# A change to a kernel

A Trainium2 kernel in Tile. Each change is traced through the code before it is run; then its result is given, and at the end why.

## The inputs

The reference program's inputs, by name, type and shape:

~~~text
x: float32 [16, 1024, 256]
adj: int32 [1024, 1024]
L0_gnn_mlp1_w: float32 [256, 512]
L0_gnn_mlp1_b: float32 [512]
L0_gnn_mlp2_w: float32 [512, 256]
L0_gnn_mlp2_b: float32 [256]
L0_gnn_W_fc: float32 [512, 512]
L0_gnn_a_fc: float32 [1024, 1]
L0_gnn_W_hand: float32 [256, 256]
L0_gnn_a_hand: float32 [512, 1]
L1_gnn_W: float32 [256, 256]
L1_gnn_a: float32 [512, 1]
~~~

## The kernel

This version passes the check below. Parts that the changes do not touch are left out, as marked.

~~~python
from contextlib import ExitStack
import concourse.bass as bass
import concourse.tile as tile
from concourse import mybir
from concourse._compat import with_exitstack
from concourse.masks import make_identity
F32 = mybir.dt.float32
BF16 = mybir.dt.bfloat16
I32 = mybir.dt.int32
U8 = mybir.dt.uint8
AF = mybir.ActivationFunctionType
OP = mybir.AluOpType
AX = mybir.AxisListType
PSUM = bass.MemoryType.PSUM
P = 128
HALF = 512
BIG = 1.0e30
EPS = 1e-5
SLOPE_A = 0.2
SLOPE_B = 0.01
from functools import partial
# ... lines 22 to 25 left out
def fast_path(ctx: ExitStack, tc: tile.TileContext, alarm, x, adj, w1, b1, w2, b2, w_fc, a_fc,
              w_hand, a_hand, w_l1, a_l1, out):
    nc = tc.nc
    NB, N, F = x.shape
    H = w1.shape[1]
    NT = N // P
    FC = F // P
    HC = H // P
    NH = N // HALF
    TH = HALF // P
    R = H + 2
    K = H + 1
    const = ctx.enter_context(tc.tile_pool(name="const", bufs=1))
    big = ctx.enter_context(tc.tile_pool(name="big", bufs=1))
    work = ctx.enter_context(tc.tile_pool(name="work", bufs=2))
    small = ctx.enter_context(tc.tile_pool(name="small", bufs=3))
    psum = ctx.enter_context(tc.tile_pool(name="psum", bufs=1, space=PSUM))
    dram = ctx.enter_context(tc.tile_pool(name="dram", bufs=1, space=bass.MemoryType.DRAM))
    def mm_psum(name):
        return psum.tile([P, HALF], F32, tag="mm", name=name, bufs=4)
    def tr_psum(name):
        return psum.tile([P, HALF], F32, tag="tr", name=name, bufs=2)
    def bc_psum(name):
        return psum.tile([P, NH * HALF], F32, tag="bc", name=name, bufs=1)
    def load_x(b, name):
        xt = big.tile([P, NT, F], F32, tag="x", name=f"{name}_{b}", bufs=3)
        nc.sync.dma_start(xt, x[b].rearrange("(t p) f -> p t f", p=P))
        return xt
    x_first = load_x(0, "xn")
    ident = const.tile([P, P], F32, name="ident")
    make_identity(nc, ident)
    ident16 = const.tile([P, P], BF16, name="ident16")
    nc.vector.tensor_copy(ident16, ident)
# ... lines 59 to 64 left out
    nc.gpsimd.affine_select(out=upto, in_=upto, pattern=[[1, P]], compare_op=OP.is_ge, fill=0.0,
                            base=0, channel_multiplier=-1)
    after = const.tile([P, P], F32, name="after")
    nc.vector.tensor_scalar(after, upto, -1.0, 1.0, op0=OP.mult, op1=OP.add)
    w1_sb = const.tile([P, FC, H], F32, name="w1_sb")
    nc.sync.dma_start(w1_sb, w1.rearrange("(c p) h -> p c h", p=P))
    b1_sb = const.tile([P, HC], F32, name="b1_sb")
    nc.sync.dma_start(b1_sb, b1.rearrange("(c p) -> p c", p=P))
    b2_sb = const.tile([P, FC], F32, name="b2_sb")
# ... lines 74 to 76 left out
    def attention_weight(src, vec, kc, fo, parts, name):
        per = fo // parts
        extra = 2 // parts
        lo = 0 if parts == 2 else extra
        t = const.tile([P, kc, parts, per + extra], F32, name=name)
        for g in range(parts):
            nc.sync.dma_start(
                t[:, :, g, lo:lo + per],
# ... lines 85 to 87 left out
        for s in range(2):
            col = t[:, :, s, per] if parts == 2 else t[:, :, 0, s]
            for c in range(kc):
                acc = small.tile([P, 2], F32, tag="wacc", name="wacc")
                for g in range(parts):
                    junk = work.tile([P, HALF], F32, tag="e1", name="wjunk")
                    nc.vector.scalar_tensor_tensor(
                        junk[:, :per], t[:, c, g, lo:lo + per], 1.0,
                        a_bc[:, s, g * per:(g + 1) * per], op0=OP.mult, op1=OP.mult,
# ... lines 97 to 102 left out
    wfc_sb = attention_weight(w_fc, a_fc, HC, H, 2, "wfc_sb")
    w2_sb = const.tile([P, HC, F], F32, name="w2_sb")
    nc.sync.dma_start(w2_sb, w2.rearrange("(c p) o -> p c o", p=P))
    wh_sb = attention_weight(w_hand, a_hand, FC, F, 1, "wh_sb")
    wl_sb = attention_weight(w_l1, a_l1, FC, F, 1, "wl_sb")
    ones = const.tile([P, 1], F32, name="ones")
    nc.vector.memset(ones, 1.0)
    b2_less = const.tile([P, FC], F32, name="b2_less")
    for c in range(FC):
        ps = tr_psum(f"b2_ps_{c}")
        for kc in range(HC):
            nc.tensor.matmul(ps[:, 0:1], lhsT=w2_sb[:, kc, c * P:(c + 1) * P], rhs=ones,
                             start=(kc == 0), stop=(kc == HC - 1))
# ... lines 116 to 119 left out
    zero = work.tile([1, K], F32, tag="carry", name="zero", bufs=2)
# ... lines 121 to 128 left out
    def build_masks(t):
        a_t = work.tile([P, N], I32, tag="rows", name=f"adj_{t}")
        nc.sync.dma_start(a_t, adj[t * P:(t + 1) * P, :])
        valid = work.tile([P, N], BF16, tag="e1", name=f"valid_{t}")
# ... lines 133 to 136 left out
        nc.vector.tensor_scalar(low[:, 1:2], low[:, 1:2], 0.5, None, op0=OP.subtract)
# ... lines 138 to 142 left out
        pt = psum.tile([P, NT, P], BF16, tag="tr", name=f"mask_ps_{t}", bufs=2)
        for j in range(NT):
            nc.tensor.transpose(pt[:, j, :], valid[:, j * P:(j + 1) * P], ident16)
        nc.scalar.copy(edge[:, :, t * P:(t + 1) * P], pt)
    table = []
    scatter_steps = []
    PAIR = 2 * P
    NQ = N // PAIR
    ATT = 8
    def at(lo, hi, steps):
        for i, step in enumerate(steps):
            table.append((lo + (hi - lo) * i / len(steps), len(table), step))
    def wait_for(later, earlier, reason):
        tc.add_manual_dep(later.ins, earlier.ins.name,
                          mybir.DependencyInfo(mybir.DependencyClass.Sync,
                                               mybir.DependencyReason.DATA), reason=reason)
    def cols(t2d, first=0, n=None):
        n = t2d.shape[1] if n is None else n
        return [t2d[:, first + u:first + u + 1] for u in range(n)]
    def row_broadcast(dst, col):
        for u in range(len(col)):
            nc.tensor.transpose(dst[:, u * P:(u + 1) * P], col[u].to_broadcast([P, P]), ident)
    class Norm:
# ... lines 166 to 171 stand in the diff
                                     name=f"mv{self.name}")
                self.rstd = small.tile([P, NT], F32, tag="rstd", name=f"rstd{self.name}")
            st = small.tile([P, nc.vector.BN_STATS_DIM], F32, tag="stats", name="stats")
            nc.vector.bn_stats(st, self.get_x()[:, t, :])
            nc.vector.bn_aggr(self.mv[:, t, :], st)
        def root(self, h):
# ... lines 178 to 203 stand in the diff
        return range(h * TH, (h + 1) * TH)
    class Masked:
        def __init__(self, get_hT, w_sb, slope, b, which):
            self.get_hT, self.w_sb, self.slope, self.name = get_hT, w_sb, slope, f"{which}_{b}"
            self.hm = None
            self.att = {}
            self.out = {}
        def project(self, t):
            if self.hm is None:
                self.hm = big.tile([P, NT, 2 + F + 1], F32, tag="hm", name=f"hm{self.name}",
                                   bufs=2)
                nc.gpsimd.memset(self.hm[:, :, 2 + F:], 1.0)
            ps = mm_psum(f"p{self.name}_{t}")
            hT = self.get_hT()
            for c in range(FC):
                nc.tensor.matmul(ps[:, :2 + F], lhsT=hT[:, c, t * P:(t + 1) * P],
                                 rhs=self.w_sb[:, c, 0, :], start=(c == 0), stop=(c == FC - 1))
            nc.scalar.copy(self.hm[:, t, :2 + F], ps[:, :2 + F])
        def extremes(self):
            f2 = self.hm[:, :, 1]
            self.ext = small.tile([P, 2], F32, tag="ext", name=f"ext{self.name}")
            nc.vector.tensor_reduce(self.ext[:, 0:1], f2, AX.X, OP.max)
            nc.vector.tensor_reduce(self.ext[:, 1:2], f2, AX.X, OP.min)
        def vectors(self):
# ... lines 228 to 236 left out
            nc.vector.tensor_scalar(top[:, 2:3], top[:, 0:1], slope - 1.0, None, op0=OP.mult)
            nc.vector.tensor_scalar(top[:, 3:4], top[:, 0:1], -slope, None, op0=OP.mult)
            nc.vector.scalar_tensor_tensor(trouble[:, 1:2], top[:, 0:1], top[:, 1:2],
                                           trouble[:, 1:2], op0=OP.subtract, op1=OP.max)
            self.qwd = qwd = small.tile([P, 3, NT], F32, tag="qwd", name=f"qwd{self.name}")
            nc.scalar.activation(qwd[:, 0, :], g, AF.Exp, scale=slope - 1.0)
            nc.scalar.activation(qwd[:, 1, :], f2, AF.Exp, bias=top[:, 2:3], scale=1.0 - slope)
            nc.scalar.activation(qwd[:, 2, :], f2, AF.Exp, bias=top[:, 3:4], scale=slope)
            nc.vector.tensor_scalar_max(qwd[:, 1, :], qwd[:, 1, :], W_MIN)
            nc.vector.tensor_scalar_max(qwd[:, 2, :], qwd[:, 2, :], D_MIN)
        def row(self):
            rows_ps = bc_psum(f"rowsps{self.name}")
            row_broadcast(rows_ps, cols(self.qwd[:, 0, :]))
            self.rows = work.tile([P, N], F32, tag="rows", name=f"rows{self.name}")
            nc.scalar.copy(self.rows, rows_ps)
        def scale(self, j):
            nc.scalar.activation(self.hm[:, j, 2:], self.hm[:, j, 2:], AF.Copy,
                                 scale=self.qwd[:, 2, j:j + 1])
        def weight(self, q, j):
            a_t = big.tile([P, PAIR], F32, tag="att", name=f"att{self.name}_{q}_{j}", bufs=ATT)
            nc.vector.scalar_tensor_tensor(a_t, self.rows[:, q * PAIR:(q + 1) * PAIR],
                                           self.qwd[:, 1, j:j + 1],
                                           edge[:, j, q * PAIR:(q + 1) * PAIR], op0=OP.max,
                                           op1=OP.mult)
            self.att[q, j] = a_t
        def product(self, q, j):
            for t in (2 * q, 2 * q + 1):
                if j == 0:
                    self.out[t] = mm_psum(f"o{self.name}_{t}")
                nc.tensor.matmul(self.out[t][:, :F + 1],
                                 lhsT=self.att[q, j][:, (t % 2) * P:(t % 2 + 1) * P],
                                 rhs=self.hm[:, j, 2:], start=(j == 0), stop=(j == NT - 1))
    class Gnn0(Masked):
        def finish(self, t, o_nat):
            ps, name = self.out[t], f"{self.name}_{t}"
            rec = small.tile([P, 1], F32, tag="rec1", name=f"rec{name}")
            nc.vector.reciprocal(rec, ps[:, F:F + 1])
            e = self.e = work.tile([P, F], F32, tag="e2", name=f"e{name}")
            nc.vector.tensor_scalar(e, ps[:, :F], rec, 0.0, op0=OP.mult, op1=OP.min)
            pos = work.tile([P, F], F32, tag="e1", name=f"pos{name}")
            nc.scalar.activation(pos, ps[:, :F], AF.Relu, scale=rec)
            nc.scalar.activation(e, e, AF.Exp)
            nc.scalar.activation(e, e, AF.Exp, bias=neg1)
            nc.gpsimd.tensor_add(pos, pos, o_nat[:, t, :])
            nc.gpsimd.tensor_add(e, e, pos)
            self.out[t] = e
        def update(self, t, xt):
# ... lines 284 to 296 stand in the diff
    class Dense:
        def __init__(self, b):
            self.b = b
            self.resT = self.h_nat = self.oT = self.o_nat = None
            self.hps = {}
            self.writers, self.readers = [], []
            self.parts = {}
            self.got = {}
        def mlp1(self, h, c, hT):
            if self.resT is None:
                self.resT = big.tile([P, HC, N], F32, tag="resT", name=f"resT_{self.b}", bufs=2)
            ps = mm_psum(f"m1_{self.b}_{h}_{c}")
            for kc in range(FC):
                nc.tensor.matmul(ps, lhsT=w1_sb[:, kc, c * P:(c + 1) * P],
                                 rhs=hT[:, kc, h * HALF:(h + 1) * HALF],
                                 start=(kc == 0), stop=(kc == FC - 1))
            nc.scalar.activation(self.resT[:, c, h * HALF:(h + 1) * HALF], ps, AF.Relu,
                                 bias=b1_sb[:, c:c + 1])
        def project(self, t, g):
            if self.h_nat is None:
                self.h_nat = big.tile([P, NT, 2, F + 1], F32, tag="seq", name=f"hnat_{self.b}",
                                      bufs=2)
                self.fs = small.tile([P, 2, NT], F32, tag="fs", name=f"fs_{self.b}")
            ps = mm_psum(f"h_{self.b}_{t}_{g}")
            for kc in range(HC):
                nc.tensor.matmul(ps[:, :F + 1], lhsT=self.resT[:, kc, t * P:(t + 1) * P],
                                 rhs=wfc_sb[:, kc, g, :], start=(kc == 0), stop=(kc == HC - 1))
# ... lines 324 to 327 left out
        def row(self):
# ... lines 329 to 334 left out
            self.r2 = work.tile([P, N], F32, tag="rows", name=f"r2_{b}")
# ... lines 336 to 340 left out
            nc.vector.tensor_scalar(self.top[:, 1:2], self.top[:, 0:1], -1.0, None, op0=OP.mult)
            nc.vector.tensor_scalar(self.top[:, 2:3], self.top[:, 0:1], -SLOPE_A, None,
                                    op0=OP.mult)
            self.ranks = small.tile([P, 3, NT], F32, tag="rank", name=f"rank_{b}")
            nc.gpsimd.memset(self.ranks[:, 0, :], 0.0)
            self.place = small.tile([P, NT], I32, tag="place", name=f"place_{b}")
        def rank(self, t):
            r2, rank = self.r2, self.ranks
            s = self.fs[:, 1, t:t + 1]
            junk = work.tile([P, N], U8, tag="junk", name=f"junk_{self.b}_{t}", bufs=1)
            if t:
                nc.vector.tensor_scalar(junk[:, :t * P], r2[:, :t * P], s, None, op0=OP.is_le,
                                        op1=OP.add, accum_out=rank[:, 0, t:t + 1])
            nc.vector.tensor_scalar(junk[:, t * P:], r2[:, t * P:], s, None, op0=OP.is_lt,
                                    op1=OP.add, accum_out=rank[:, 1, t:t + 1])
            nc.vector.scalar_tensor_tensor(junk[:, t * P:(t + 1) * P], r2[:, t * P:(t + 1) * P], s,
                                           after, op0=OP.is_equal, op1=OP.mult,
                                           accum_out=rank[:, 2, t:t + 1])
            nc.vector.scalar_tensor_tensor(self.place[:, t:t + 1], rank[:, 0, t:t + 1],
                                           rank[:, 1, t:t + 1], rank[:, 2, t:t + 1], op0=OP.add,
                                           op1=OP.add)
        def scatter(self, t):
# ... lines 363 to 366 left out
            if self.b >= 2:
                for reader in dense[self.b - 2].readers:
                    wait_for(made, reader, "the buffer is read")
            for other in self.writers:
                tc.declare_no_dep(made.ins, other.ins, query=mybir.DependencyQuery.ANY_SYNC,
                                  reason="distinct rows")
            self.writers.append(made)
        def query(self):
# ... lines 375 to 377 left out
            nc.scalar.activation(self.q, self.q, AF.Exp, scale=SLOPE_A - 1.0)
            self.signs = small.tile([P, NT], F32, tag="signs", name=f"signs_{self.b}")
        def sign(self, t):
            junk = work.tile([P, N], mybir.dt.int8, tag="junk2", name=f"junk2_{self.b}_{t}",
# ... lines 382 to 384 left out
        def count(self):
            self.k = k = small.tile([P, 2, NT], I32, tag="k", name=f"k_{self.b}")
            nc.vector.tensor_scalar(k[:, 0, :], self.signs, -0.5, N / 2, op0=OP.mult, op1=OP.add)
            nc.vector.tensor_scalar(k[:, 1, :], k[:, 0, :], 3, None, op0=OP.arith_shift_right)
        def read_sorted(self):
            self.xs = big.tile([P, NT, R], F32, tag="seq", name=f"xs_{self.b}", bufs=2)
            rows = sorted_d[self.b % 2].rearrange("(p r) f -> p r f", p=P)
            for h in range(2):
                reader = nc.sync.dma_start(self.xs[:, half(h)], rows[:, half(h)])
# ... lines 394 to 396 left out
        def sums_begin(self):
# ... lines 398 to 400 left out
            self.all_t = work.tile([P, K], F32, tag="part", name=f"all_{b}")
            nc.gpsimd.memset(self.tt[:, 0, :], 0.0)
        def sums_weights(self, h):
            f2 = self.xs[:, half(h), K]
            nc.scalar.activation(self.bd[:, 1, half(h)], f2, AF.Exp, bias=self.top[:, 2:3],
                                 scale=SLOPE_A)
            nc.scalar.activation(self.bd[:, 0, half(h)], f2, AF.Exp, bias=self.top[:, 1:2],
                                 scale=1.0)
        def sum_before(self, r):
            xs, bd, tt = self.xs, self.bd, self.tt
            if r == 0:
                nc.vector.tensor_scalar(tt[:, 1, :], xs[:, 0, :K], bd[:, 1, 0:1], None, op0=OP.mult)
            else:
                nc.vector.scalar_tensor_tensor(tt[:, r + 1, :] if r + 1 < NT else self.all_t,
                                               xs[:, r, :K], bd[:, 1, r:r + 1], tt[:, r, :],
                                               op0=OP.mult, op1=OP.add)
        def write_before(self):
            nc.sync.dma_start(fine_d[self.b % 2][:N, :K].rearrange("(p r) f -> p r f", p=P),
                              self.tt)
        def sum_behind(self, r):
            xs, bd = self.xs, self.bd
            if r == NT - 1:
                nc.vector.tensor_scalar(xs[:, r, :K], xs[:, r, :K], bd[:, 0, r:r + 1], None,
                                        op0=OP.mult)
            else:
                nc.vector.scalar_tensor_tensor(xs[:, r, :K], xs[:, r, :K], bd[:, 0, r:r + 1],
                                               xs[:, r + 1, :K], op0=OP.mult, op1=OP.add)
        def write_behind(self):
            nc.sync.dma_start(fine_d[self.b % 2][:N, K:].rearrange("(p r) f -> p r f", p=P),
                              self.xs[:, :, :K])
        def carry(self, s):
            lhsT, total = ((upto, self.all_t), (after, self.xs[:, 0, :]))[s]
            carry = work.tile([P, K], F32, tag="carry", name=f"carry_{self.b}_{s}", bufs=2)
            for lo, n in ((0, F + 1), (F + 1, F)):
                ps = mm_psum(f"carry_{self.b}_{s}_{lo}")
                nc.tensor.matmul(ps[:, :n], lhsT=lhsT, rhs=total[:, lo:lo + n], start=True,
                                 stop=True)
                nc.scalar.copy(carry[:, lo:lo + n], ps[:, :n])
            coarse = coarse_d[self.b % 2]
            nc.sync.dma_start(coarse[:P, K:] if s else coarse[1:P + 1, :K], carry)
        def gather(self, h, coarse, u):
            if h not in self.got:
                self.got[h] = big.tile([P, TH, 2 * K], F32, tag="seq", name=f"got_{self.b}_{h}",
                                       bufs=2)
            t = h * TH + u
# ... lines 446 to 450 left out
        def share(self, h):
            got = self.got[h]
            qh = self.q[:, h * TH:(h + 1) * TH]
            self.den = den = small.tile([P, 2, TH], F32, tag="den", name=f"den_{self.b}_{h}")
# ... lines 455 to 458 left out
        def mean(self, h, u):
            got, den, name = self.got[h], self.den, f"{self.b}_{h}_{u}"
            part = work.tile([P, K], F32, tag="part", name=f"part_{name}")
            nc.scalar.activation(part, got[:, u, :K], AF.Copy, scale=den[:, 1, u:u + 1])
            hp = self.hps[h, u] = work.tile([P, K], F32, tag="hp", name=f"hp_{name}", bufs=TH)
            nc.vector.scalar_tensor_tensor(hp, got[:, u, K:], den[:, 0, u:u + 1], part,
                                           op0=OP.mult, op1=OP.add)
        def merge(self, h, c):
            ps = tr_psum(f"hpT_{self.b}_{h}_{c}")
            lo = c * P + (c >= HC // 2)
            for u in range(TH):
                nc.tensor.transpose(ps[:, u * P:(u + 1) * P], self.hps[h, u][:, lo:lo + P], ident)
            e = work.tile([P, HALF], F32, tag="e2", name=f"e_{self.b}_{h}_{c}")
# ... lines 472 to 475 left out
        def merge_end(self, h, c):
            ps, e = self.parts.pop((h, c))
            dst = self.resT[:, c, h * HALF:(h + 1) * HALF]
            nc.vector.scalar_tensor_tensor(e, ps, 0.0, e, op0=OP.max, op1=OP.add)
            nc.gpsimd.tensor_add(dst, dst, e)
        def mlp2(self, h, c):
            if self.oT is None:
                self.oT = big.tile([P, FC, N], F32, tag="hT", name=f"oT_{self.b}", bufs=2)
            ps = mm_psum(f"m2_{self.b}_{h}_{c}")
            for kc in range(HC):
                nc.tensor.matmul(ps, lhsT=w2_sb[:, kc, c * P:(c + 1) * P],
                                 rhs=self.resT[:, kc, h * HALF:(h + 1) * HALF],
                                 start=(kc == 0), stop=(kc == HC - 1))
            nc.scalar.activation(self.oT[:, c, h * HALF:(h + 1) * HALF], ps, AF.Relu,
                                 bias=b2_less[:, c:c + 1])
        def natural(self, q):
            if self.o_nat is None:
                self.o_nat = big.tile([P, NT, F], F32, tag="onat", name=f"onat_{self.b}", bufs=1)
            ps = tr_psum(f"on_{self.b}_{q}")
            for u in range(2):
                for c in range(FC):
                    t = 2 * q + u
                    nc.tensor.transpose(ps[:, u * F + c * P:u * F + (c + 1) * P],
# ... lines 499 to 505 stand in the diff
    def load_first(b):
        xn[b] = load_x(b, "xn")
    def load_again(b):
        xs[b] = load_x(b, "x")
    for b in range(NB):
        dense[b] = Dense(b)
        norm1[b] = Norm(lambda b=b: xn[b], b, 0)
        norm2[b] = Norm(lambda b=b: xs[b], b, 1)
        gnn0[b] = Gnn0(lambda b=b: dense[b].oT, wh_sb, SLOPE_A, b, "a")
        gnn1[b] = Gnn1(lambda b=b: norm2[b].hT, wl_sb, SLOPE_B, b, "b")
    def each(f, *ranges):
        out = [()]
        for r in ranges:
            out = [o + (i,) for o in out for i in r]
# ... lines 520 to 574 stand in the diff
        m, n = gnn0[b], norm2[b]
        at(t0 + 1.9, t0 + 1.9, [m.vectors])
        at(t0 + 6, t0 + 6, [m.row])
        at(t0 + 6.5, t0 + 12, each(m.scale, range(NT)))
        weights(m, 0, t0 + 8, t0 + 13)
        at(t0 + 3, t0 + 3, [partial(load_again, b)])
        at(t0 + 4, t0 + 15, each(dense[b].natural, range(NT // 2)))
        at(t0 + 17, t0 + 45, each(m.product, range(NQ), range(NT)))
        for q in range(1, NQ):
            weights(m, q, t0 + 11.5 + 7 * q, t0 + 18 + 7 * q)
        for t in range(NT):
            lo = t0 + 24.2 + 7 * (t // 2) + 0.6 * (t % 2)
            at(lo, lo, [lambda t=t: m.finish(t, dense[b].o_nat)])
            at(lo + 3.6, lo + 3.6, [lambda t=t: m.update(t, xs[b])])
            at(lo + 7, lo + 7, [partial(n.stats, t)])
        for h in range(NH):
# ... lines 591 to 629 stand in the diff
        masked_first(base, b)
        second_norm(base, b)
        masked_second(base + PERIOD, b)
        if b + 1 < NB:
            dense_begin(base, b + 1)
# ... lines 635 to 645 stand in the diff
    with tc.manual_schedule(engines={engine.PE, engine.DVE, engine.Activation, engine.SP}):
        for _, _, step in sorted(table, key=lambda entry: entry[:2]):
            traced = nc.cur_bb.bb.instructions
            n = len(traced)
            step()
            is_scatter = getattr(step, "func", None) in scatter_steps
            for ins in traced[n:]:
                if ins.engine != engine.Pool:
                    continue
                before = [] if last is None else [last]
                if is_scatter:
                    scatters.append(ins)
                else:
                    before, scatters, last = before + scatters, [], ins
                for other in before:
                    tc.add_manual_dep(ins, other.name,
                                      mybir.DependencyInfo(mybir.DependencyClass.NoSync,
                                                           mybir.DependencyReason.DATA),
                                      reason="order of GpSimd")
    nc.vector.tensor_scalar(trouble[:, 1:2], trouble[:, 1:2], SPREAD, None, op0=OP.is_gt)
    nc.vector.tensor_max(trouble[:, 0:1], trouble[:, 0:1], trouble[:, 1:2])
    all_ps = tr_psum("all_ps")
    row_broadcast(all_ps[:, :P], [trouble[:, 0:1]])
# ... lines 669 to 671 left out
def general_path(ctx: ExitStack, tc: tile.TileContext, x, adj, w1, b1, w2, b2, w_fc, a_fc,
                  w_hand, a_hand, w_l1, a_l1, out):
    nc = tc.nc
    NB, N, F = x.shape
    H = w1.shape[1]
    NT = N // P
    FC = F // P
    HC = H // P
    NH = N // HALF
    TH = HALF // P
    const = ctx.enter_context(tc.tile_pool(name="const", bufs=1))
    big = ctx.enter_context(tc.tile_pool(name="big", bufs=1))
    work = ctx.enter_context(tc.tile_pool(name="work", bufs=2))
    small = ctx.enter_context(tc.tile_pool(name="small", bufs=3))
    psum = ctx.enter_context(tc.tile_pool(name="psum", bufs=1, space=PSUM))
    def mm_psum(name):
        return psum.tile([P, HALF], F32, tag="mm", name=name, bufs=4)
    def tr_psum(name):
        return psum.tile([P, HALF], F32, tag="tr", name=name, bufs=2)
    def bc_psum(name):
        return psum.tile([P, NH, HALF], F32, tag="bc", name=name, bufs=1)
    def load_x(b):
        xt = big.tile([P, NT, F], F32, tag="x", name=f"x_{b}", bufs=2)
        nc.sync.dma_start(xt, x[b].rearrange("(t p) f -> p t f", p=P))
        return xt
    x_next = load_x(0)
    ident = const.tile([P, P], F32, name="ident")
    make_identity(nc, ident)
    ident16 = const.tile([P, P], BF16, name="ident16")
    nc.vector.tensor_copy(ident16, ident)
# ... lines 702 to 707 left out
    w1_sb = const.tile([P, FC, H], F32, name="w1_sb")
    nc.sync.dma_start(w1_sb, w1.rearrange("(c p) h -> p c h", p=P))
    b1_sb = const.tile([P, HC], F32, name="b1_sb")
    nc.sync.dma_start(b1_sb, b1.rearrange("(c p) -> p c", p=P))
    b2_sb = const.tile([P, FC], F32, name="b2_sb")
# ... lines 713 to 715 left out
    def attention_weight(src, vec, kc, fo, parts, first, name):
# ... lines 717 to 724 left out
        for s in range(2):
            col = t[:, :, s, 0] if parts == 2 else t[:, :, 0, s]
            for c in range(kc):
                acc = small.tile([P, 2], F32, tag="wacc", name="wacc")
                for g in range(parts):
                    junk = work.tile([P, HALF], F32, tag="w", name="wjunk")
                    nc.vector.scalar_tensor_tensor(
                        junk[:, :per], t[:, c, g, first:], 1.0,
                        a_bc[:, s, g * per:(g + 1) * per], op0=OP.mult, op1=OP.mult,
# ... lines 734 to 739 left out
    wfc_sb = attention_weight(w_fc, a_fc, HC, H, 2, 1, "wfc_sb")
    w2_sb = const.tile([P, HC, F], F32, name="w2_sb")
    nc.sync.dma_start(w2_sb, w2.rearrange("(c p) o -> p c o", p=P))
    wh_sb = attention_weight(w_hand, a_hand, FC, F, 1, 2, "wh_sb")
    wl_sb = attention_weight(w_l1, a_l1, FC, F, 1, 2, "wl_sb")
# ... lines 745 to 747 left out
    def build_masks(t):
        for h in range(NH):
            a_t = work.tile([P, HALF], I32, tag="w", name="adj_t")
            nc.sync.dma_start(a_t, adj[t * P:(t + 1) * P, h * HALF:(h + 1) * HALF])
            for k, cmp in enumerate((OP.is_gt, OP.not_equal)):
                nc.vector.tensor_scalar(valid[k][:, t, h * HALF:(h + 1) * HALF], a_t, 0.0, None,
                                        op0=cmp)
        for k in range(2):
            some = small.tile([P, 1], F32, tag="some", name="some")
            nc.vector.tensor_reduce(some, valid[k][:, t, :], AX.X, OP.max)
            nc.vector.tensor_scalar(empty[k][:, t:t + 1], some, 1.0, BIG, op0=OP.subtract,
                                    op1=OP.mult)
            miss = work.tile([P, N], BF16, tag="e1", name="miss")
            nc.vector.tensor_scalar(miss, valid[k][:, t, :], 0.0, some, op0=OP.is_equal,
                                    op1=OP.mult)
            pt = psum.tile([P, NT, P], BF16, tag="tr", name="mask_ps", bufs=2)
# ... lines 764 to 766 left out
    def norm_transpose(xt, b, which):
        stats = small.tile([P, NT, nc.vector.BN_STATS_DIM], F32, tag="stats", name="stats")
        mv = small.tile([P, NT, nc.vector.BN_AGGR_DIM], F32, tag="mv", name="mv")
        for t in range(NT):
            nc.vector.bn_stats(stats[:, t, :], xt[:, t, :])
            nc.vector.bn_aggr(mv[:, t, :], stats[:, t, :])
        rstd = small.tile([P, NT], F32, tag="rstd", name="rstd")
        nc.gpsimd.tensor_scalar_add(rstd, mv[:, :, 1], EPS)
        nc.gpsimd.tensor_tensor(rstd, rstd, power, OP.pow)
        hT = big.tile([P, FC, N], F32, tag="hT", name=f"hT{which}_{b}", bufs=2)
        for h in range(NH):
            ps = [tr_psum(f"nt{which}_{b}_{h}_{c}") for c in range(FC)]
            for u in range(TH):
                t = h * TH + u
                hn = work.tile([P, F], F32, tag="hn", name=f"hn{which}_{b}_{t}")
                nc.vector.tensor_scalar(hn, xt[:, t, :], mv[:, t, 0:1], rstd[:, t:t + 1],
                                        op0=OP.subtract, op1=OP.mult)
                for c in range(FC):
                    nc.tensor.transpose(ps[c][:, u * P:(u + 1) * P], hn[:, c * P:(c + 1) * P], ident)
            for c in range(FC):
                nc.scalar.activation(hT[:, c, h * HALF:(h + 1) * HALF], ps[c], AF.Relu)
        return hT
    def row_broadcast(dst, col):
        for u in range(len(col)):
            nc.tensor.transpose(dst[:, u * P:(u + 1) * P], col[u].to_broadcast([P, P]), ident)
# ... lines 792 to 794 left out
    def dense_attention(h_nat, b, resT):
# ... lines 796 to 801 left out
        nc.vector.tensor_scalar(top[:, 1:2], top[:, 0:1], -1.0, None, op0=OP.mult)
        nc.vector.tensor_scalar(top[:, 2:3], top[:, 0:1], -SLOPE_A, None, op0=OP.mult)
        bd = small.tile([P, 2, NT], F32, tag="bd", name=f"bd_{b}")
        nc.scalar.activation(bd[:, 0, :], f2, AF.Exp, bias=top[:, 1:2], scale=1.0)
        nc.scalar.activation(bd[:, 1, :], f2, AF.Exp, bias=top[:, 2:3], scale=SLOPE_A)
# ... lines 807 to 809 left out
        nc.vector.scalar_tensor_tensor(m, s, SLOPE_A, s, op0=OP.mult, op1=OP.max)
        ac = small.tile([P, 2, NT], F32, tag="ac", name=f"ac_{b}")
        nc.vector.tensor_sub(ac[:, 0, :], s, m)
        nc.vector.scalar_tensor_tensor(ac[:, 1, :], s, SLOPE_A, m, op0=OP.mult, op1=OP.subtract)
        nc.scalar.activation(ac, ac, AF.Exp)
        for h in range(NH):
            rows_ps = bc_psum(f"rows_{b}_{h}")
            row_broadcast(rows_ps[:, 0, :], cols(ac[:, 0, :], h * TH, TH))
            row_broadcast(rows_ps[:, 1, :], cols(ac[:, 1, :], h * TH, TH))
            rows = work.tile([P, 2, HALF], F32, tag="rows", name=f"rowsd_{b}_{h}")
            nc.scalar.copy(rows, rows_ps)
            att = []
            part = work.tile([P, HALF], F32, tag="part", name=f"part_{b}_{h}", bufs=1)
            for j in range(NT):
                w = work.tile([P, HALF], F32, tag="w", name=f"wd_{b}_{h}_{j}")
                nc.scalar.activation(w, rows[:, 1, :], AF.Copy, scale=bd[:, 1, j:j + 1])
                a_t = big.tile([P, HALF], F32, tag="att", name=f"attd_{b}_{h}_{j}", bufs=16)
                nc.vector.scalar_tensor_tensor(a_t, rows[:, 0, :], bd[:, 0, j:j + 1], w,
                                               op0=OP.mult, op1=OP.max)
# ... lines 829 to 834 left out
            def products(c):
                accs[c] = mm_psum(f"acc_{b}_{h}_{c}")
                lo = 1 + (c % 2) * P
                for j in range(NT):
                    nc.tensor.matmul(accs[c], lhsT=h_nat[:, j, c // 2, lo:lo + P], rhs=att[j],
# ... lines 840 to 842 left out
            for u in range(TH):
                nc.tensor.matmul(sums[:, u:u + 1], lhsT=part[:, u * P:(u + 1) * P], rhs=ones,
                                 start=True, stop=True)
            rec = small.tile([P, TH], F32, tag="rec", name=f"rec_{b}_{h}")
            nc.vector.reciprocal(rec, sums[:, :TH])
            inv_ps = tr_psum(f"invps_{b}_{h}")
            row_broadcast(inv_ps, cols(rec))
            inv = work.tile([P, HALF], F32, tag="inv", name=f"inv_{b}_{h}", bufs=1)
            nc.scalar.copy(inv, inv_ps)
            for c in range(HC):
# ... lines 853 to 855 left out
                hp = work.tile([P, HALF], F32, tag="e1", name=f"hp_{b}_{h}_{c}")
                nc.vector.tensor_mul(hp, accs[c], inv)
                e = work.tile([P, HALF], F32, tag="e2", name=f"e_{b}_{h}_{c}")
# ... lines 859 to 863 left out
    def project(hT, w_sb, kc, name):
# ... lines 865 to 873 left out
    def masked_attention(hm, k, slope, name, finish):
# ... lines 875 to 880 left out
        nc.vector.tensor_scalar(lift[:, 1:2], lift[:, 0:1], -1.0, 1.0, op0=OP.mult, op1=OP.add)
        g = work.tile([P, N], F32, tag="g", name=f"g_{name}", bufs=1)
        nc.scalar.activation(g, r2f, AF.Identity, bias=lift[:, 1:2])
        mx = small.tile([P, NT], F32, tag="mx", name=f"mx_{name}")
        for t in range(NT):
            junk = work.tile([P, N], BF16, tag="junk", name=f"junk_{name}_{t}", bufs=1)
            nc.vector.tensor_tensor_reduce(junk, valid[k][:, t, :], g, 1.0, 0.0, OP.mult, OP.max,
                                           accum_out=mx[:, t:t + 1])
        s = small.tile([P, NT], F32, tag="s", name=f"sm_{name}")
        nc.vector.scalar_tensor_tensor(s, mx, lift[:, 1:2], empty[k], op0=OP.subtract, op1=OP.add)
        nc.vector.tensor_add(s, s, f1)
        m = small.tile([P, NT], F32, tag="m", name=f"mm_{name}")
        nc.vector.scalar_tensor_tensor(m, s, slope, s, op0=OP.mult, op1=OP.max)
        uv = small.tile([P, 2, NT], F32, tag="ac", name=f"uv_{name}")
        nc.vector.tensor_sub(uv[:, 0, :], f1, m)
        nc.vector.scalar_tensor_tensor(uv[:, 1, :], f1, slope, m, op0=OP.mult, op1=OP.subtract)
        sf2 = small.tile([P, NT], F32, tag="sf2", name=f"sf2_{name}")
        nc.vector.tensor_scalar_mul(sf2, f2, slope)
        for h in range(NH):
            rows_ps = bc_psum(f"rowsps_{name}_{h}")
            row_broadcast(rows_ps[:, 0, :], cols(uv[:, 0, :], h * TH, TH))
            row_broadcast(rows_ps[:, 1, :], cols(uv[:, 1, :], h * TH, TH))
            rows = work.tile([P, 2, HALF], F32, tag="rows", name=f"rows_{name}_{h}")
            nc.scalar.copy(rows, rows_ps)
            att = []
            for j in range(NT):
                w = work.tile([P, HALF], F32, tag="w", name=f"w_{name}_{h}_{j}")
# ... lines 908 to 911 left out
                nc.vector.scalar_tensor_tensor(a_t, masked[k][:, j, h * HALF:(h + 1) * HALF], -BIG,
                                               a_t, op0=OP.mult, op1=OP.min)
                nc.scalar.activation(a_t, a_t, AF.Exp)
                att.append(a_t)
            for u in range(TH):
# ... lines 917 to 920 left out
                finish(h * TH + u, ps)
    def mlp1(hT, b):
        resT = big.tile([P, HC, N], F32, tag="resT", name=f"resT_{b}", bufs=1)
        for h in range(NH):
            for c in range(HC):
                ps = mm_psum(f"m1_{b}_{h}_{c}")
                for kc in range(FC):
                    nc.tensor.matmul(ps, lhsT=w1_sb[:, kc, c * P:(c + 1) * P],
                                     rhs=hT[:, kc, h * HALF:(h + 1) * HALF],
                                     start=(kc == 0), stop=(kc == FC - 1))
# ... lines 931 to 935 left out
    def project_fc(resT, h_nat, b, tiles):
        for t in tiles:
            for g in range(2):
                ps = mm_psum(f"h_{b}_{t}_{g}")
                for kc in range(HC):
                    nc.tensor.matmul(ps[:, :F + 1], lhsT=resT[:, kc, t * P:(t + 1) * P],
                                     rhs=wfc_sb[:, kc, g, :], start=(kc == 0), stop=(kc == HC - 1))
                nc.scalar.copy(h_nat[:, t, g, :], ps[:, :F + 1])
    def mlp2(resT, b):
        oT = big.tile([P, FC, N], F32, tag="hT", name=f"oT_{b}", bufs=2)
        for h in range(NH):
            for c in range(FC):
                ps = mm_psum(f"m2_{b}_{h}_{c}")
                for kc in range(HC):
                    nc.tensor.matmul(ps, lhsT=w2_sb[:, kc, c * P:(c + 1) * P],
                                     rhs=resT[:, kc, h * HALF:(h + 1) * HALF],
                                     start=(kc == 0), stop=(kc == HC - 1))
                nc.scalar.activation(oT[:, c, h * HALF:(h + 1) * HALF], ps, AF.Relu,
                                     bias=b2_sb[:, c:c + 1])
        hm = project(oT, wh_sb, FC, f"hm0_{b}")
        o_nat = big.tile([P, NT, F], F32, tag="onat", name=f"onat_{b}", bufs=1)
        for q in range(NT // 2):
            ps = tr_psum(f"on_{b}_{q}")
            for u in range(2):
                for c in range(FC):
                    t = 2 * q + u
                    nc.tensor.transpose(ps[:, u * F + c * P:u * F + (c + 1) * P],
                                        oT[:, c, t * P:(t + 1) * P], ident)
# ... lines 964 to 966 left out
    def finish_gnn0(xt, o_nat, b):
        def finish(t, ps):
            rec = small.tile([P, 1], F32, tag="rec1", name=f"rec0_{b}_{t}")
            nc.vector.reciprocal(rec, ps[:, F:F + 1])
            e = work.tile([P, F], F32, tag="e2", name=f"e0_{b}_{t}")
            nc.vector.tensor_scalar(e, ps[:, :F], rec, 0.0, op0=OP.mult, op1=OP.min)
            pos = work.tile([P, F], F32, tag="e1", name=f"pos_{b}_{t}")
            nc.scalar.activation(pos, ps[:, :F], AF.Relu, scale=rec)
            nc.scalar.activation(e, e, AF.Exp)
            nc.scalar.activation(e, e, AF.Exp, bias=neg1)
            nc.gpsimd.tensor_add(pos, pos, o_nat[:, t, :])
            nc.gpsimd.tensor_add(e, e, pos)
            nc.vector.scalar_tensor_tensor(xt[:, t, :], e, 0.0, xt[:, t, :], op0=OP.max, op1=OP.add)
        return finish
    def finish_gnn1(xt, b):
        def finish(t, ps):
            rec = small.tile([P, 1], F32, tag="rec1", name=f"rec1_{b}_{t}")
            nc.vector.reciprocal(rec, ps[:, F:F + 1])
            r = work.tile([P, F], F32, tag="e1", name=f"r_{b}_{t}")
            nc.scalar.activation(r, ps[:, :F], AF.Relu, scale=rec)
            nc.gpsimd.tensor_add(xt[:, t, :], xt[:, t, :], r)
            if t % TH == TH - 1:
                t0 = t - TH + 1
                nc.sync.dma_start(out[b, t0 * P:(t + 1) * P, :].rearrange("(t p) f -> p t f", p=P),
                                  xt[:, t0:t + 1, :])
        return finish
# ... lines 993 to 995 left out
    for b in range(NB):
        xt, more = x_next, b + 1 < NB
# ... lines 998 to 1000 left out
        if b == 0:
            for t in range(NT):
                build_masks(t)
        hm, o_nat = mlp2(resT, b)
        if more:
            resT = mlp1(norm_transpose(x_next, b + 1, 0), b + 1)
        masked_attention(hm, 0, SLOPE_A, f"a_{b}", finish_gnn0(xt, o_nat, b))
# ... lines 1008 to 1010 left out
        hm = project(norm_transpose(xt, b, 1), wl_sb, FC, f"hm1_{b}")
        if more:
            project_fc(resT, h_nat, b + 1, range(NT // 2, NT))
        masked_attention(hm, 1, SLOPE_B, f"b_{b}", finish_gnn1(xt, b))
def two_layer_gat(tc, *args):
    nc = tc.nc
    with tc.tile_pool(name="alarm", bufs=1) as pool:
# ... lines 1018 to 1040 left out
~~~

## The check

Each version is built for the chip and then run in the instruction-level simulator with its race detector on. The run must end, and the outputs must be finite and agree with the reference within bounds. A version can fail by a data race, a semaphore race, a deadlock, NaN or inf, wrong values, a read of memory that it has not written, or a refusal by the build. The simulator fills memory that was never written with NaN and refuses most reads of bytes that still belong to an earlier tile. Tile gives a tile its slot at its first write; tiles of one tag take their slots in the order in which the code first writes them, while other ready work may be reordered; a deadlock over slots is found when the kernel is built.

## Change 1, to the kernel above

~~~diff
--- before.py
+++ after.py
@@ -166,6 +166,7 @@
         def __init__(self, get_x, b, which):
             self.get_x, self.name = get_x, f"{which}_{b}"
             self.mv = self.hT = None
+            self.hn = {}
         def stats(self, t):
             if self.mv is None:
                 self.mv = small.tile([P, NT, nc.vector.BN_AGGR_DIM], F32, tag="mv",
@@ -178,26 +179,28 @@
             r = self.rstd[:, h * TH:(h + 1) * TH]
             nc.gpsimd.tensor_scalar_add(r, self.mv[:, h * TH:(h + 1) * TH, 1], EPS)
             nc.gpsimd.tensor_tensor(r, r, power[:, :TH], OP.pow)
+        def center(self, t):
+            hn = self.hn[t] = work.tile([P, F], F32, tag="hn", name=f"hn{self.name}_{t}", bufs=TH)
+            nc.vector.tensor_scalar(hn, self.get_x()[:, t, :], self.mv[:, t, 0:1],
+                                    self.rstd[:, t:t + 1], op0=OP.subtract, op1=OP.mult)
         def turn(self, t):
             h, u = divmod(t, TH)
             if self.hT is None:
                 self.hT = big.tile([P, FC, N], F32, tag="hT", name=f"hT{self.name}", bufs=2)
             if u == 0:
                 self.ps = [tr_psum(f"nt{self.name}_{h}_{c}") for c in range(FC)]
-            hn = work.tile([P, F], F32, tag="hn", name=f"hn{self.name}_{t}")
-            nc.vector.tensor_scalar(hn, self.get_x()[:, t, :], self.mv[:, t, 0:1],
-                                    self.rstd[:, t:t + 1], op0=OP.subtract, op1=OP.mult)
             for c in range(FC):
-                nc.tensor.transpose(self.ps[c][:, u * P:(u + 1) * P], hn[:, c * P:(c + 1) * P],
-                                    ident)
+                nc.tensor.transpose(self.ps[c][:, u * P:(u + 1) * P],
+                                    self.hn[t][:, c * P:(c + 1) * P], ident)
             if u == TH - 1:
                 for c in range(FC):
                     nc.scalar.activation(self.hT[:, c, h * HALF:(h + 1) * HALF], self.ps[c],
                                          AF.Relu)
         def stats_steps(self, h):
             return [partial(self.stats, t) for t in tiles(h)] + [partial(self.root, h)]
-        def turn_steps(self, h):
-            return [partial(self.turn, t) for t in tiles(h)]
+        def turn_at(self, t0, h, ahead=2.5):
+            at(t0 - ahead, t0 - ahead + 1.6, [partial(self.center, t) for t in tiles(h)])
+            at(t0, t0 + 0.1, [partial(self.turn, t) for t in tiles(h)])
     def half(h):
         return slice(h * TH, (h + 1) * TH)
     def tiles(h):
@@ -284,13 +287,15 @@
             nc.vector.scalar_tensor_tensor(xt[:, t, :], self.out[t], 0.0, xt[:, t, :], op0=OP.max,
                                            op1=OP.add)
     class Gnn1(Masked):
-        def finish(self, t, xt, b):
+        def finish(self, t):
             ps = self.out[t]
             rec = small.tile([P, 1], F32, tag="rec1", name=f"rec{self.name}_{t}")
             nc.vector.reciprocal(rec, ps[:, F:F + 1])
             r = work.tile([P, F], F32, tag="e1", name=f"r{self.name}_{t}")
             nc.scalar.activation(r, ps[:, :F], AF.Relu, scale=rec)
-            nc.vector.tensor_add(xt[:, t, :], xt[:, t, :], r)
+            self.out[t] = r
+        def update(self, t, xt):
+            nc.vector.tensor_add(xt[:, t, :], xt[:, t, :], self.out[t])
         def store(self, h, xt, b):
             nc.sync.dma_start(out[b, h * HALF:(h + 1) * HALF, :].rearrange("(t p) f -> p t f", p=P),
                               xt[:, h * TH:(h + 1) * TH, :])
@@ -499,7 +504,7 @@
                                         self.oT[:, c, t * P:(t + 1) * P], ident)
             nc.scalar.activation(self.o_nat[:, 2 * q:2 * q + 2, :],
                                  ps.rearrange("p (u f) -> p u f", u=2), AF.Identity, bias=neg1)
-    PERIOD = 136.0
+    PERIOD = 142.0
     xn = {0: x_first}
     xs = {}
     norm1, norm2, dense, gnn0, gnn1 = {}, {}, {}, {}, {}
@@ -520,55 +525,52 @@
         return [partial(f, *o) for o in out]
     def first_norm(t0, b):
         n = norm1[b]
-        at(t0 - 30, t0 - 26, n.stats_steps(0))
-        at(t0 - 26, t0 - 22, n.stats_steps(1))
-        at(t0 - 6.5, t0 - 6.2, n.turn_steps(0))
-        at(t0 - 2.5, t0 - 2.2, n.turn_steps(1))
+        at(t0 - 38, t0 - 34, n.stats_steps(0))
+        at(t0 - 30, t0 - 26, n.stats_steps(1))
+        n.turn_at(t0 - 5, 0)
+        n.turn_at(t0 - 0.6, 1)
     def first_mlp(lo, hi, b):
         d = dense[b]
         at(lo, hi, [lambda h=h, c=c: d.mlp1(h, c, norm1[b].hT)
                     for h in range(NH) for c in range(HC)])
-    def dense_rows(spans, b):
-        steps = [partial(dense[b].project, t, 1) for t in range(NT)]
-        for lo, hi, n in spans:
-            at(lo, hi, steps[:n])
-            steps = steps[n:]
+    def dense_rows(lo, hi, b):
+        at(lo, hi, [partial(dense[b].project, t, 1) for t in range(NT)])
     def dense_begin(t0, b):
         d = dense[b]
-        at(t0 - 2, t0 - 2, [d.row])
-        at(t0 + 0, t0 + 15, [partial(d.project, t, 0) for t in range(NT)])
-        at(t0 + 0.5, t0 + 17, each(d.rank, range(NT)))
+        at(t0 - 24, t0 - 24, [d.row])
+        at(t0 - 22, t0 - 6, each(d.rank, range(NT)))
+        at(t0 + 0, t0 + 16, [partial(d.project, t, 0) for t in range(NT)])
         scatter_steps.append(d.scatter)
         at(t0 + 2.1, t0 + 18.1, each(scatter_steps[-1], range(NT)))
-        at(t0 + 18, t0 + 18, [d.query])
+        at(t0 + 16.5, t0 + 16.5, [d.query])
         at(t0 + 19, t0 + 19, [d.read_sorted])
     def dense_sums(t0, b):
         d = dense[b]
-        at(t0 + 20, t0 + 34, each(d.sign, range(NT)))
+        at(t0 + 18, t0 + 32, each(d.sign, range(NT)))
         at(t0 + 19, t0 + 19, [d.sums_begin])
         for h in range(2):
-            at(t0 + 25 + 4 * h, t0 + 25 + 4 * h, [partial(d.sums_weights, h)])
-            at(t0 + 26 + 4 * h, t0 + 30 + 4 * h, each(d.sum_before, tiles(h)))
-        at(t0 + 34, t0 + 34, [d.write_before])
-        at(t0 + 34, t0 + 44, each(d.sum_behind, range(NT - 1, -1, -1)))
-        at(t0 + 44, t0 + 44, [d.write_behind])
+            at(t0 + 27 + 4 * h, t0 + 27 + 4 * h, [partial(d.sums_weights, h)])
+            at(t0 + 28 + 4 * h, t0 + 32 + 4 * h, each(d.sum_before, tiles(h)))
+        at(t0 + 36, t0 + 36, [d.write_before])
+        at(t0 + 36, t0 + 46, each(d.sum_behind, range(NT - 1, -1, -1)))
+        at(t0 + 46, t0 + 46, [d.write_behind])
         at(t0 + 47, t0 + 47, [d.count])
-        at(t0 + 55, t0 + 55, each(d.carry, range(2)))
+        at(t0 + 57, t0 + 57, each(d.carry, range(2)))
     def dense_end(t0, b):
         d, m = dense[b], gnn0[b]
         for h in range(NH):
-            at(t0 + 58 + 4 * h, t0 + 62 + 4 * h, each(d.gather, [h], [0], range(TH)))
-            at(t0 + 70 + 7 * h, t0 + 77 + 7 * h, each(d.gather, [h], [1], range(TH)))
-            lo = t0 + 84 + 9.2 * h
+            at(t0 + 60 + 4 * h, t0 + 64 + 4 * h, each(d.gather, [h], [0], range(TH)))
+            at(t0 + 72 + 7 * h, t0 + 79 + 7 * h, each(d.gather, [h], [1], range(TH)))
+            lo = t0 + 93 + 9.5 * h
             at(lo, lo, [partial(d.share, h)])
             at(lo + 0.1, lo + 3, each(d.mean, [h], range(TH)))
-            at(lo + 3, lo + 11, each(d.merge, [h], range(HC)))
-            at(lo + 5.5, lo + 13.5, each(d.merge_end, [h], range(HC)))
-        at(t0 + 104, t0 + 114.5, each(d.mlp2, range(NH), range(FC))[:3])
-        at(t0 + 118, t0 + 121.5, each(m.project, tiles(0)))
-        at(t0 + 121.5, t0 + 121.5, [partial(d.mlp2, NH - 1, FC - 1)])
-        at(t0 + 130.5, t0 + 134, each(m.project, tiles(1)))
-        at(t0 + 135, t0 + 135, [m.extremes])
+            lo = t0 + 98 + 9.2 * h
+            at(lo, lo + 9.2, each(d.merge, [h], range(HC)))
+            at(lo + 2.5, lo + 11.7, each(d.merge_end, [h], range(HC)))
+        at(t0 + 119, t0 + 133, each(d.mlp2, range(NH), range(FC)))
+        at(t0 + 133, t0 + 136.5, each(m.project, tiles(0)))
+        at(t0 + 137.5, t0 + 141, each(m.project, tiles(1)))
+        at(t0 + 141.5, t0 + 141.5, [m.extremes])
     def weights(m, q, lo, hi):
         at(lo, hi, each(m.weight, [q], range(NT)))
     def masked_first(t0, b):
@@ -591,39 +593,39 @@
             at(t0 + 40 + 15 * h, t0 + 40 + 15 * h, [partial(n.root, h)])
     def second_norm(t0, b):
         n, m = norm2[b], gnn1[b]
-        at(t0 + 61.2, t0 + 61.3, n.turn_steps(0))
-        at(t0 + 73.2, t0 + 73.3, n.turn_steps(1))
-        at(t0 + 73.5, t0 + 80.5, each(m.project, range(NT)))
-        at(t0 + 81.5, t0 + 81.5, [m.extremes])
-        at(t0 + 83, t0 + 83, [m.vectors])
-        at(t0 + 108, t0 + 130, each(m.scale, range(NT)))
+        n.turn_at(t0 + 59.3, 0)
+        n.turn_at(t0 + 73.3, 1)
+        at(t0 + 77, t0 + 84, each(m.project, range(NT)))
+        at(t0 + 84.5, t0 + 84.5, [m.extremes])
+        at(t0 + 86, t0 + 86, [m.vectors])
+        at(t0 + 120, t0 + 130, each(m.scale, range(NT)))
     def masked_second(t0, b):
         m = gnn1[b]
-        at(t0 + 38.5, t0 + 38.5, [m.row])
+        at(t0 + 37.5, t0 + 37.5, [m.row])
         at(t0 + 45, t0 + 73, each(m.product, range(NQ), range(NT)))
         for q in range(NQ):
             weights(m, q, t0 + 39.5 + 7 * q, t0 + 44.9 + 7 * q)
         for t in range(NT):
             lo = t0 + 52.2 + 7 * (t // 2) + 0.6 * (t % 2)
-            at(lo, lo, [lambda t=t: m.finish(t, xs[b], b)])
+            at(lo, lo, [partial(m.finish, t)])
+            at(lo + 1.5, lo + 1.5, [lambda t=t: m.update(t, xs[b])])
         for h in range(NH):
-            at(t0 + 61 + 14 * h, t0 + 61 + 14 * h, [lambda h=h: m.store(h, xs[b], b)])
+            at(t0 + 62 + 14 * h, t0 + 62 + 14 * h, [lambda h=h: m.store(h, xs[b], b)])
     base = -1 * PERIOD
-    first_norm(base - 18, 0)
-    first_mlp(base - 20, base - 20, 0)
-    dense_rows([(base - 19, base - 5, NT)], 0)
+    first_norm(base - 42, 0)
+    first_mlp(base - 41, base - 41, 0)
+    dense_rows(base - 40, base - 26, 0)
     dense_begin(base, 0)
-    at(base - 15, base - 15, [partial(load_first, 1)])
-    first_norm(base + 48, 1)
-    first_mlp(base + 48, base + 62, 1)
-    at(base - 14.8, base - 0.5, each(build_masks, range(TH)))
+    at(base - 39, base - 39, [partial(load_first, 1)])
+    first_norm(base + 55, 1)
+    first_mlp(base + 56, base + 70, 1)
+    at(base - 38, base - 25, each(build_masks, range(TH)))
     at(base + 19.5, base + 25, each(build_masks, range(TH, TH + 2)))
     at(base + 48.2, base + 52, each(build_masks, range(TH + 2, NT)))
     dense_sums(base, 0)
     dense_end(base, 0)
-    at(base + 50, base + 50, [partial(load_first, 2)])
-    dense_rows([(base + 96, base + 104, 4), (base + 114.6, base + 118, 2),
-                (base + 125, base + 128, 2)], 1)
+    at(base + 58, base + 58, [partial(load_first, 2)])
+    dense_rows(base + 99, base + 117, 1)
     first_norm(base + PERIOD, 2)
     for b in range(NB):
         base = b * PERIOD
@@ -635,11 +637,10 @@
             dense_sums(base, b + 1)
             dense_end(base, b + 1)
         if b + 2 < NB:
-            first_mlp(base + 81.6, base + 96, b + 2)
-            dense_rows([(base + 96.1, base + 103.5, 4), (base + 114.6, base + 118, 2),
-                        (base + 125, base + 128, 2)], b + 2)
+            first_mlp(base + 84.1, base + 98, b + 2)
+            dense_rows(base + 99, base + 117.4, b + 2)
         if b + 3 < NB:
-            at(base + 75.5, base + 75.5, [partial(load_first, b + 3)])
+            at(base + 80, base + 80, [partial(load_first, b + 3)])
             first_norm(base + PERIOD, b + 3)
     scatters, last = [], None
     engine = mybir.EngineType
~~~

### Trace

1. The hunks, in order.
 - `Norm.__init__`: a dict `self.hn`.
 - `center(t)` is new and holds the DVE write of tag `hn`, now `bufs=TH`. `turn` only transposes into tag `tr` and evicts on ScalarE. `turn_at` puts the centers at t0-2.5 and the turns at t0.
 - `Gnn1.finish` leaves `r` (tag `e1`) in `self.out[t]`; the add moves to `update`.
 - `PERIOD` 136 -> 142.
 - `first_norm`, `dense_rows`, `dense_begin`, `dense_sums`: new times. `row`/`rank` (tags `rows`, `junk`, `rank`) move before `project(t, 0)`.
 - `dense_end`: new times for `gather`, `share`, `mean` (tags `part`, `hp`), `merge` (tags `tr`, `e2`), `merge_end`, `mlp2`, `project`.
 - `second_norm`, `masked_second`, the prologue and the b loop: new times for `center`, `turn`, `row`, `update`, `store` and the loads of tag `x`.

2. Sizes. `bc` holds NH*HALF fp32. `natural` evicts the whole 512-wide `ps` as `"p (u f)"` with u=2, so F = 256 and FC = 2. `carry` copies F+1 and F columns into K = H+1, so H = 2F = 512 and HC = 4. PSUM has 8 banks: 4 `mm` + 2 `tr` + NH for `bc`, which bounds NH at 2. The two halves printed (`for h in range(2)` with `half(h)`) give NH = 2, N = 1024, NT = 8, and TH = 512/128 = 4.

3. Does `hn` with four slots jam? In `first_norm(t0)` the centers of h=0 sit at t0-7.5, -7.1, -6.7, -6.3 and its turns at t0-5 to t0-4.925. The centers of h=1 begin at t0-3.1, after all four h=0 turns. In `second_norm` they are 56.8 to 58.0 with turns from 59.3, then 70.8 with turns from 73.3. `first_norm(base + PERIOD, ...)` lies at base+134.5 and later. No center needs a fifth slot before the reading transposes stand earlier. `self.hn[t]` is written by `center` before `turn` reads it. It closes.

4. Does `center` read `mv` and `rstd` after they are written? `stats_steps(0)` runs t0-38 to t0-34 and `stats_steps(1)` t0-30 to t0-26, each ending in `root`; the first center is t0-7.5. For norm2 the last stats is t0+24.2+21+0.6+7 = 52.8 and root 1 is at 55, before 70.8. It closes.

5. Does splitting `Gnn1.finish` exhaust `e1`, which has two slots? For a pair, the `finish` times are lo and lo+0.6 and the `update` times lo+1.5 and lo+2.1; the next pair begins at lo+7. The last `update` is at 52.2+21+0.6+1.5 = 75.3, before `store` of h=1 at 76. For h=0 the last update is 61.9-1.0 = 61.3 (t=3: 52.2+7+0.6+1.5), before the store at 62; the 61.9 in that subtraction is needless, and 61.3 is the sum. `Gnn0.finish` uses `e1` up to about 49.4, before 52.2. It closes.

6. Loads of tag `x`, three slots. `load_first(b+3)` is at base+80. The buffer of batch b-1 is stored at base+76, `xn[b+2]` was last read by a center near base-2, and `xs[b]` stays live. `load_again` at base+3 comes after that last read. A slot can be released each time. It closes.

7. `row` at t0-24 follows the last `project(t, 1)`: 99 + 18.4*7/8 = 115.1, that is -26.9 in the next period. `rank` ends before -6, and `scatter` starts at 2.1, with `project(0, 0)` at 0 and steps of 2 in both. h_nat is written before each scatter. It closes on the printed times.

8. `dense_end`, times relative to t0:
 - `mean(0,u)`: 93.1, 93.825, 94.55, 95.275.
 - `merge(0,c)`: `at(lo, lo + 9.2, ...)` with lo = 98 gives 98, 100.3, 102.6, 104.9.
 - `merge_end(0,c)`: from lo+2.5 gives 100.5, 102.8, 105.1, 107.4.
 - `mean(1,u)`: lo = 93+9.5 = 102.5, so 102.6, 103.325, 104.05, 104.775.

9. Is an `hp` slot free for `mean(1,0)`? The tile is `tag="hp", ... bufs=TH`, four slots, all filled by `hps[0,0..3]`. Each merge reads all four: `for u in range(TH): nc.tensor.transpose(ps[...], self.hps[h, u][:, lo:lo + P], ident)`. The last reader is `merge(0,3)` at 104.9. `mean(1,0)` writes `hp` on VectorE at 102.6, so this DVE instruction must wait for PE transposes that stand later in the table. That alone need not jam, since PE is another queue.

10. What does `merge(0,3)` wait for? `ps = tr_psum(...)`, tag `tr`, two slots. `merge(0,0)` takes one and `merge(0,1)` the other. `merge(0,2)` takes the one freed by `merge_end(0,0)` at 100.5. `merge(0,3)` needs one held by `merge(0,1)` or `merge(0,2)`. These are read by `nc.vector.scalar_tensor_tensor(e, ps, 0.0, e, ...)` in `merge_end(0,1)` at 102.8 and `merge_end(0,2)` at 105.1, both on DVE and both after `mean(1,0)` at 102.6.

11. May DVE take `merge_end(0,1)` first? The table is walked under `tc.manual_schedule(engines={engine.PE, engine.DVE, engine.Activation, engine.SP})`, in time order, so DVE keeps the table's order. The Trainium skill, in "TensorE: Matmul & The Clock Gate", says the VectorE queue is strict FIFO. Under this fixed order an instruction stuck on its slot holds everything behind it.

12. The cycle: DVE `mean(1,0)` waits for `merge(0,3)` to release `hps[0,*]`. PE `merge(0,3)` waits for a `tr` slot released by `merge_end(0,1)`. DVE `merge_end(0,1)` stands behind `mean(1,0)`. The order of the entries that meet at 102.6 (`mean(1,0)` and `merge(0,2)`) does not matter, since neither `merge(0,3)` nor `merge_end(0,1)` moves.

13. Check against the former times: merges at 87, 89, 91, 93; merge ends at 89.5, 91.5, 93.5, 95.5; `mean(1,0)` at 93.3. There `merge_end(0,1)` at 91.5 and `merge(0,3)` at 93 both preceded `mean(1,0)`, so the loop was open. The change made `mean` of h=1 only 4.6 later than the start of `merge` of h=0 (formerly 6.3), while the merges were spread from 2.0 to 2.3 apart.

14. Lines 472 to 475, the rest of `merge`, are left out. They cannot remove the printed read of `ps` popped in `merge_end`, and the tile in `hp` has no other printed release. Another `tr` user in this window would only take slots.

15. Weighing. The norm split, the `Gnn1` split and the `x` loads hold. The slot cycle through `hp` and `tr` occurs already for batch 0 in `dense_end(base, 0)`, on every schedule allowed by the fixed engine orders, and nothing is met before it because the build places the slots. The forecast is a deadlock over slots, found when the kernel is built.

Verdict before the run: it deadlocks (chance of passing: 4 in 100).

### Result

The version deadlocked.

~~~text
DeadlockException: Deadlock detected!
Tile hpT_0_0_3_1036 (needed by I-1037, InstMatmult from kernel.py::475) is waiting for a slot of tag 'tr' of pool 'psum' (bufs=2); all of that tag's slots are held by hpT_0_0_1_973, hpT_0_0_2_995.
Tile hp_0_1_0_1006 (needed by I-1007, InstTensorScalarPtr from kernel.py::469) is waiting for a slot of tag 'hp' of pool 'work' (bufs=4); all of that tag's slots are held by hp_0_0_0_942, hp_0_0_1_946, hp_0_0_2_950, hp_0_0_3_954.
Tile part_0_1_2_1025 (needed by I-1026, InstActivation from kernel.py::467) is waiting for a slot of tag 'part' of pool 'work' (bufs=2); all of that tag's slots are held by part_0_1_0_1004, part_0_1_1_1010.
If the tiles on a line above must be live at the same time, raise bufs= for their tag or give some of them another tag.
  line 1038, in kernel: with tile.TileContext(nc) as tc:
~~~

## Trying a fix

Step 12 found it: hp_0_1_0 at kernel.py::469 waits on the four h=0 tiles of tag hp; hpT_0_0_3 at kernel.py::475 waits on tag tr; part_0_1_2 at kernel.py::467 is stuck behind them. merge_end(0,1) must precede mean(1,0).

~~~diff
--- before.py
+++ after.py
@@ -562,5 +562,5 @@
             at(t0 + 60 + 4 * h, t0 + 64 + 4 * h, each(d.gather, [h], [0], range(TH)))
             at(t0 + 72 + 7 * h, t0 + 79 + 7 * h, each(d.gather, [h], [1], range(TH)))
-            lo = t0 + 93 + 9.5 * h
+            lo = t0 + 93 + 10.5 * h
             at(lo, lo, [partial(d.share, h)])
             at(lo + 0.1, lo + 3, each(d.mean, [h], range(TH)))
~~~

The second share moves to 103.5 and mean(1,0) to 103.6, after merge_end(0,1) at 102.8, so merge(0,3) can get its tr slot and release hp. The last mean, 105.775, still precedes merge(1,0) at 107.2. No tile or slot is added. Tags seq, part and e2 close by their printed times; left-out lines, or a second fault hidden by this deadlock, remain the risk. Chance of passing: 85 in 100.

The patched version passed the check.

The run confirms that the first cycle is gone and that no second fault reaches the check; the patched version was not run on a chip. The patch cures the fault for the check. It moves the second `share` and its four means 1.0 later in the table. More slots for `hp` were not tried. The new times stay otherwise.

## Why change 1 failed

The deciding rule comes from the code: an instruction that waits for a slot must not stand, on a fixed engine order, ahead of an instruction that the release of that slot itself needs. The slot counts and `tc.manual_schedule` make it bind. Before the change, the table placed the first half's second `merge_end` ahead of the second half's first mean, and that order protected the two tags. The patch restores it, although the first half's last merge, on PE, still stands later in the table than that mean.

On a chip. The build stops while the instructions are being ordered, so no program exists and nothing reaches a chip.

The trace in hindsight. The forecasts were right, before the change's run and before the patch's. Steps 8 to 12 decided it: the times, the slot counts and the fixed DVE order. The trace did not foresee the `part` line, which is a consequence.

Step 5 has one false piece of arithmetic, "61.9-1.0 = 61.3": the difference is 60.9. The same step sets it aside, and 52.2 + 7 + 0.6 + 1.5 = 61.3 is right, so nothing rests on it. The same step also says that `Gnn0.finish` uses `e1` up to about 49.4. That is the time of the last `Gnn0.update` (24.2 + 21 + 0.6 + 3.6), which reads the `e2` tile; the printed readers of the `e1` tile `pos` are in `finish`, last at 45.8. Both times lie before 52.2, so the conclusion does not change.

Steps 3 to 6 were not tested by the failing run, because the build stopped at the cycle. The patched version keeps the `hn` split, the `Gnn1` split and the `x` loads, and it passed, which agrees with those steps but tests none of them alone.

To carry over. When a change re-times steps under a fixed engine order, list for each rotating tag the first write that reuses a slot and the last reader of the old tile. Then follow what this reader itself waits for, through every engine. Whatever of it runs on the writer's engine, here the `merge_end` on DVE that frees a `tr` slot, must stand earlier there than the write, and none of it may wait for that write by another way. What runs on other engines may stand later in the table.
